# A change to a kernel

A Trainium2 kernel in Tile for eight cores. Each change is traced through the code before it is run; then its result is given, and at the end why.

## The inputs

From the reference program:

~~~python
kernel_name = 'mk_xattn_ffn_d1_seqx_r8_41d876'
~~~

The reference program's inputs, by name, type and shape, before any split over the cores:

~~~text
x: bfloat16 [4, 256, 256]
ctx_1024: bfloat16 [4, 256, 128]
L0_xattn_in_proj_w: bfloat16 [256, 128]
L0_xattn_conv_w: bfloat16 [256, 4]
L0_xattn_conv_b: bfloat16 [256]
L0_xattn_x_proj_w: bfloat16 [40, 256]
L0_xattn_dt_proj_w: bfloat16 [256, 8]
L0_xattn_dt_proj_b: bfloat16 [256]
L0_xattn_A_log: bfloat16 [256, 16]
L0_xattn_D: bfloat16 [256]
L0_ffn_wg: bfloat16 [8, 256]
L0_ffn_gate_w: bfloat16 [8, 256, 512]
L0_ffn_up_w: bfloat16 [8, 256, 512]
L0_ffn_down_w: bfloat16 [8, 512, 256]
L0_ffn_shared_gate_w: bfloat16 [256, 512]
L0_ffn_shared_up_w: bfloat16 [256, 512]
L0_ffn_shared_down_w: bfloat16 [512, 256]
~~~

## The kernel

This version passes the check below.

~~~python
import numpy as np
import ml_dtypes
import concourse.bass as bass
import concourse.tile as tile
from concourse import mybir
BF = mybir.dt.bfloat16
F32 = mybir.dt.float32
AF = mybir.ActivationFunctionType
ALU = mybir.AluOpType
GROUPS = [list(range(8))]
def input_shard_spec():
    return {
        "ctx_1024": (("core_b", "hbm"), None, None),
        "L0_xattn_dt_proj_w": ("core_a", None),
        "L0_xattn_dt_proj_b": ("core_a",),
        "L0_xattn_A_log": ("core_a", None),
        "L0_xattn_D": ("core_a",),
    }
def _consts():
    p = np.arange(128)
    m = np.arange(128)
    sel = (p[:, None, None] % 32 == 8 * np.arange(4)[None, :, None] + m[None, None, :] // 16)
    win = np.arange(248)[None, :] == 120 + m[:, None] // 16
    parts = [sel.reshape(128, 512), win]
    return np.concatenate([a.astype(np.float32) for a in parts], axis=1).astype(ml_dtypes.bfloat16)
def kernel(tc, ins, outs):
    nc = tc.nc
    x, ctx = ins["x"], ins["ctx_1024"]
    out = outs[0]
    c_sel = nc.inline_tensor(_consts(), name="kconst_b")
    with tc.sbuf_pool(name="c", bufs=1) as cp, tc.sbuf_pool(name="w", bufs=1) as wp, tc.sbuf_pool(
        name="s", bufs=1
    ) as sp, tc.psum_pool(name="pa", bufs=3) as pa, tc.psum_pool(name="pb", bufs=2) as pb, tc.psum_pool(
        name="pm", bufs=1
    ) as pm, tc.manual_schedule():
        body(tc, nc, ins, x, ctx, out, c_sel, cp, wp, sp, pa, pb, pm)
def body(tc, nc, ins, x, ctx, out, c_sel, cp, wp, sp, pa, pb, pm):
    V, S, G, T, Q = nc.vector, nc.scalar, nc.gpsimd, nc.tensor, nc.sync
    NU = 4
    cw = sp.tile([128, 2, 4], BF, name="cw")
    ipw = sp.tile([128, 2, 128], BF, name="ipw")
    ctxn = sp.tile([128, 2, 128], BF, name="ctxn")
    cvb = sp.tile([128, 2], BF, name="cvb")
    zr = sp.tile([128, 256], BF, name="zr")
    xk = [sp.tile([64, 256], BF, name=f"xk{c}") for c in range(2)]
    dtl = sp.tile([8, 256], BF, name="dtl")
    xbc = sp.tile([128, 2, 256], BF, name="xbc")
    dtw = sp.tile([128, 8], BF, name="dtw")
    alog = sp.tile([128, 16], BF, name="alog")
    dtb = sp.tile([128, 1], BF, name="dtb")
    dD = sp.tile([128, 1], BF, name="dD")
    wgn = sp.tile([8, 256], BF, name="wgn")
    csel = cp.tile([128, 760], BF, name="csel")
    ident = cp.tile([128, 128], BF, name="ident")
    id32 = cp.tile([128, 128], F32, name="id32")
    xpw = ins["L0_xattn_x_proj_w"]
    S.preload_act_table_set("silu_and_others")
    Q.dma_start(out=cw[:], in_=ins["L0_xattn_conv_w"].rearrange("(k p) d -> p k d", p=128))
    Q.dma_start(out=ipw[:], in_=ins["L0_xattn_in_proj_w"].rearrange("(k p) d -> p k d", p=128))
    Q.dma_start(out=ctxn[:], in_=ctx[0].rearrange("(k p) d -> p k d", p=128))
    Q.dma_start(out=dtl[:], in_=xpw[0:8, :])
    for i in range(2):
        Q.dma_start(
            out=xbc[:, i, :], in_=xpw[8 + 16 * i : 24 + 16 * i, :].unsqueeze(0).to_broadcast([8, 16, 256])
        )
    Q.dma_start(out=csel[:], in_=c_sel[:, :])
    Q.dma_start(out=wgn[:], in_=ins["L0_ffn_wg"][:, :])
    pid = nc.partition_id()
    h = pid // 4
    S.dma_start(out=zr[:], in_=x.rearrange("b l c -> (b l) c")[bass.ds((pid % 4) * 256 + (pid // 4) * 128, 128), :])
    for c in range(2):
        S.dma_start(out=xk[c][:], in_=x[:, bass.ds(pid * 16 + 128 * c, 16), :])
    G.memset(ident[:], 0.0)
    G.affine_select(
        out=ident[:], in_=ident[:], compare_op=ALU.not_equal, fill=1.0, base=0, pattern=[[-1, 128]],
        channel_multiplier=1,
    )
    G.dma_start(out=cvb[:], in_=ins["L0_xattn_conv_b"].rearrange("(k p) -> p k", p=128))
    G.dma_start(out=dtw[:], in_=ins["L0_xattn_dt_proj_w"][:, :])
    G.dma_start(out=dtb[:], in_=ins["L0_xattn_dt_proj_b"][:].unsqueeze(1))
    G.dma_start(out=alog[:], in_=ins["L0_xattn_A_log"][:, :])
    G.dma_start(out=dD[:], in_=ins["L0_xattn_D"][:].unsqueeze(1))
    sel = csel[:, 0:512]
    win = csel[:, 512:760]
    gw = wp.tile([128, 9, 2, 512], BF, name="gw")
    uw = wp.tile([128, 9, 2, 512], BF, name="uw")
    dw = wp.tile([128, 9, 4, 256], BF, name="dw")
    def load(t, n, pat, e0, e1):
        if e0 == 8:
            Q.dma_start(out=t[:, 8], in_=ins[f"L0_ffn_shared_{n}_w"].rearrange(pat[2:], p=128))
        else:
            Q.dma_start(out=t[:, e0:e1], in_=ins[f"L0_ffn_{n}_w"][e0:e1].rearrange(pat, p=128))
    GP, DP = "e (k p) i -> p e k i", "e (k p) i -> p e k i"
    GP1, DP1 = "  (k p) i -> p k i", "  (k p) i -> p k i"
    load(gw, "gate", GP1, 8, 9)
    load(uw, "up", GP1, 8, 9)
    for e in range(0, 8, 2):
        load(gw, "gate", GP, e, e + 2)
    for e in range(0, 6, 2):
        load(uw, "up", GP, e, e + 2)
    warm = cp.tile([128, 256], BF, name="warm")
    V.memset(warm[:], 0.0)
    pwm = pm.tile([128, 256], F32, name="pwm", tag="misc")
    def keep_warm(n):
        for _ in range(n):
            T.matmul(pwm[:], lhsT=warm[:, 0:128], rhs=warm[:], start=True, stop=True)
    keep_warm(9)
    ctxT = sp.tile([128, 259], BF, name="ctxT")
    V.memset(ctxT[:, 0:3], 0.0)
    dA = [[sp.tile([128, 4, 130], F32, name=f"dA{c}{q}") for q in range(NU)] for c in range(2)]
    dBu = [[sp.tile([128, 4, 130], BF, name=f"dBu{c}{q}") for q in range(NU)] for c in range(2)]
    hs = [[sp.tile([128, 4, 130], F32, name=f"hs{c}{q}") for q in range(NU)] for c in range(2)]
    hc = [[sp.tile([128, 4, 128], BF, name=f"hc{c}{q}") for q in range(NU)] for c in range(2)]
    dub = [[sp.tile([128, 4, 128], BF, name=f"dub{c}{q}") for q in range(NU)] for c in range(2)]
    eps = cp.tile([128, 1], F32, name="eps")
    nhalf = cp.tile([128, 1], F32, name="nhalf")
    V.memset(eps[:], 1e-5)
    V.memset(nhalf[:], -0.5)
    for c in range(2):
        for q in range(NU):
            V.memset(dA[c][q][:, :, 0:2], 0.0)
            V.memset(dBu[c][q][:, :, 0:2], 0.0)
    V.tensor_copy(id32[:], ident[:])
    cw32 = sp.tile([128, 4], F32, name="cw32")
    diag = sp.tile([128, 2, 4, 128], BF, name="diag")
    wk = sp.tile([128, 2, 4, 128], BF, name="wk")
    V.tensor_copy(cw32[:], cw[:, 1, :])
    for i, k in ((0, 0), (0, 1), (0, 2), (0, 3), (1, 0)):
        V.tensor_scalar(
            out=diag[:, i, k, :], in0=ident[:], scalar1=cw[:, i, k : k + 1], scalar2=None, op0=ALU.mult
        )
    for k in range(1, 4):
        S.activation(diag[:, 1, k, :], ident[:], AF.Copy, scale=cw32[:, k : k + 1])
    pw = [pa.tile([128, 512], F32, name="pw", tag="a") for _ in range(2)]
    T.matmul(pw[0][:], lhsT=ipw[:, 0, :], rhs=diag[:, 0].rearrange("p k e -> p (k e)"), start=True, stop=True)
    T.matmul(pw[1][:], lhsT=ipw[:, 1, :], rhs=diag[:, 1].rearrange("p k e -> p (k e)"), start=True, stop=True)
    pt = pb.tile([128, 2, 128], BF, name="pt", tag="b")
    for i in range(2):
        T.transpose(pt[:, i, :], ctxn[:, i, :], ident[:])
    ptd = pb.tile([8, 128], BF, name="ptd", tag="b")
    T.transpose(ptd[:], dtw[:], ident[:])
    wkf = wk[:].rearrange("p a k e -> p a (k e)")
    V.tensor_copy(wkf[:, 0, 0:256], pw[0][:, 0:256])
    S.copy(wkf[:, 0, 256:512], pw[0][:, 256:512])
    V.tensor_copy(ctxT[:, 3:259], pt[:].rearrange("p k d -> p (k d)"))
    S.copy(wkf[:, 1, 0:256], pw[1][:, 0:256])
    V.tensor_copy(wkf[:, 1, 256:512], pw[1][:, 256:512])
    dtwT = sp.tile([8, 128], BF, name="dtwT")
    V.tensor_copy(dtwT[:], ptd[:])
    pu = pa.tile([128, 2, 256], F32, name="pu", tag="a")
    for i in range(2):
        for k in range(4):
            T.matmul(pu[:, i, :], lhsT=wk[:, i, k, :], rhs=ctxT[:, k : k + 256], start=(k == 0), stop=(k == 3))
    u = sp.tile([128, 2, 256], BF, name="u")
    for i in range(2):
        S.activation(u[:, i, :], pu[:, i, :], AF.Silu, bias=cvb[:, i : i + 1])
    S.preload_act_table_set("natural_log_exp_and_others")
    pwd = pb.tile([128, 2, 128], F32, name="pwd", tag="b")
    for k in range(2):
        T.matmul(pwd[:, k, :], lhsT=dtl[:, k * 128 : (k + 1) * 128], rhs=dtwT[:], start=True, stop=True)
    ptb = pa.tile([128, 4, 128], BF, name="ptb", tag="a")
    for i in range(2):
        for k in range(2):
            T.transpose(ptb[:, 2 * i + k, :], xbc[:, i, k * 128 : (k + 1) * 128], ident[:])
    wdt = sp.tile([128, 2, 128], BF, name="wdt")
    V.tensor_copy(wdt[:], pwd[:])
    wbc = sp.tile([128, 2, 2, 128], BF, name="wbc")
    V.tensor_copy(wbc[:].rearrange("p a b c -> p (a b c)"), ptb[:].rearrange("p a b -> p (a b)"))
    A = sp.tile([128, 16], F32, name="A")
    S.activation(A[:], alog[:], AF.Exp)
    selA = sp.tile([128, 32, 16], BF, name="selA")
    um = sp.tile([128, 256], BF, name="um")
    pd = pb.tile([128, 256], F32, name="pd", tag="b")
    for k in range(2):
        T.matmul(pd[:], lhsT=wdt[:, k, :], rhs=u[:, k, :], start=(k == 0), stop=(k == 1))
    pbc = pa.tile([128, 2, 256], F32, name="pbc", tag="a")
    for i in range(2):
        for k in range(2):
            T.matmul(pbc[:, i, :], lhsT=wbc[:, i, k, :], rhs=u[:, k, :], start=(k == 0), stop=(k == 1))
    dm = sp.tile([128, 256], F32, name="dm")
    de = sp.tile([128, 256], F32, name="de")
    dl = sp.tile([128, 256], F32, name="dl")
    bc = sp.tile([128, 2, 256], BF, name="bc")
    delta = sp.tile([128, 256], BF, name="delta")
    du = sp.tile([128, 256], BF, name="du")
    CS = [slice(0, 128), slice(128, 256)]
    V.tensor_scalar(out=dm[:, CS[0]], in0=pd[:, CS[0]], scalar1=dtb[:], scalar2=40.0, op0=ALU.add, op1=ALU.min)
    V.tensor_copy(um[:], u[:].rearrange("p k l -> p (k l)")[:, bass.ds(h * 256, 256)])
    V.tensor_scalar(out=dm[:, CS[1]], in0=pd[:, CS[1]], scalar1=dtb[:], scalar2=40.0, op0=ALU.add, op1=ALU.min)
    S.activation(de[:, CS[0]], dm[:, CS[0]], AF.Exp)
    S.activation(dl[:, CS[0]], de[:, CS[0]], AF.Ln, bias=1.0)
    S.activation(de[:, CS[1]], dm[:, CS[1]], AF.Exp)
    S.activation(dl[:, CS[1]], de[:, CS[1]], AF.Ln, bias=1.0)
    V.tensor_tensor(
        selA[:], sel.rearrange("p (r n) -> p r n", n=16), A[:].unsqueeze(1).to_broadcast([128, 32, 16]), op=ALU.mult
    )
    V.tensor_copy(bc[:, 0, :], pbc[:, 0, :])
    for c in range(2):
        V.scalar_tensor_tensor(delta[:, CS[c]], pd[:, CS[c]], dtb[:], dl[:, CS[c]], op0=ALU.add, op1=ALU.max)
        V.tensor_tensor(du[:, CS[c]], delta[:, CS[c]], um[:, CS[c]], op=ALU.mult)
    units = [(c, q) for c in range(2) for q in range(NU)]
    def feed(c, q):
        cs = CS[c]
        qs = slice(32 * q, 32 * q + 32)
        pA = pa.tile([128, 4, 128], F32, name="pA", tag="a")
        pB = pb.tile([128, 4, 128], F32, name="pB", tag="b")
        for r in range(4):
            T.matmul(
                pA[:, r, :], lhsT=selA[qs, 8 * r : 8 * r + 8, :].rearrange("p a n -> p (a n)"), rhs=delta[qs, cs],
                start=True, stop=True,
            )
        for r in range(4):
            T.matmul(pB[:, r, :], lhsT=sel[qs, 128 * r : 128 * r + 128], rhs=du[qs, cs], start=True, stop=True)
        S.activation(dA[c][q][:, :, 2:130], pA[:], AF.Exp, scale=-1.0)
        if (c, q) == (0, 0):
            dub[0][0] = pB
        else:
            S.copy(dub[c][q][:], pB[:])
    def drive(c, q):
        V.tensor_tensor(
            dBu[c][q][:, :, 2:130], dub[c][q][:],
            bc[:, 0, CS[c]].unsqueeze(1).to_broadcast([128, 4, 128]), op=ALU.mult,
        )
    def scan(c, q):
        V.tensor_tensor_scan(
            hs[c][q][:].rearrange("p a l -> p (a l)"), dA[c][q][:].rearrange("p a l -> p (a l)"),
            dBu[c][q][:].rearrange("p a l -> p (a l)"), 0.0, op0=ALU.mult, op1=ALU.add,
        )
    def readout(c, q):
        if c == 0:
            G.tensor_copy(dBu[1][q][:, :, 1:2], hs[0][q][:, :, 129:130])
        G.tensor_tensor(
            hc[c][q][:], hs[c][q][:, :, 2:130], bc[:, 1, CS[c]].unsqueeze(1).to_broadcast([128, 4, 128]), op=ALU.mult
        )
    pys = {}
    def fold(c, q):
        if q == 0:
            pys[c] = pm.tile([128, 128], F32, name="py", tag="py")
            T.matmul(pys[c][:], lhsT=diagD[:], rhs=um[:, CS[c]], start=True, stop=False)
        for r in range(4):
            g = 4 * q + r
            T.matmul(
                pys[c][:], lhsT=win[:, 120 - 8 * g : 248 - 8 * g], rhs=hc[c][q][:, r, :], start=False, stop=(g == 15)
            )
    X = [sp.tile([128, 8, 16], F32, name=f"X{c}") for c in range(2)]
    F = [sp.tile([128, 4, 256], BF, name=f"F{c}") for c in range(2)]
    sz = sp.tile([128, 256], F32, name="sz")
    diagD = sp.tile([128, 128], BF, name="diagD")
    yg = [sp.tile([128, 128], F32, name=f"yg{c}") for c in range(2)]
    def gate(c):
        V.tensor_tensor(yg[c][:], pys[c][:], sz[:, CS[c]], op=ALU.mult)
    def exchange(c):
        with tc.collective(replica_groups=GROUPS, shared_outs=[X[c][:]], sems=1) as cc:
            (rs,) = cc.sems
            n = cc.remote_dma_broadcast_einops(
                X[c][:], yg[c][:], remote_sem=rs, rearrange="R p (S a) -> S p R a"
            )
            cc.wait_inc(rs, n, acquire=[X[c][:]])
    feed(0, 0)
    drive(0, 0)
    feed(0, 1)
    scan(0, 0)
    G.tensor_scalar(out=diagD[:], in0=ident[:], scalar1=dD[:], scalar2=None, op0=ALU.mult)
    V.tensor_copy(bc[:, 1, :], pbc[:, 1, :])
    readout(0, 0)
    feed(0, 2)
    drive(0, 1)
    drive(0, 2)
    scan(0, 1)
    feed(0, 3)
    zst = sp.tile([128, 6], F32, name="zst")
    zmv = sp.tile([128, 2], F32, name="zmv")
    V.bn_stats(zst[:], zr[:])
    V.bn_aggr(zmv[:], zst[:])
    zve = sp.tile([128, 1], F32, name="zve")
    zrs = sp.tile([128, 1], F32, name="zrs")
    G.tensor_tensor(zve[:], zmv[:, 1:2], eps[:], op=ALU.add)
    G.tensor_tensor(zrs[:], zve[:], nhalf[:], op=ALU.pow)
    readout(0, 1)
    drive(0, 3)
    scan(0, 2)
    readout(0, 2)
    zn = sp.tile([128, 256], F32, name="zn")
    V.tensor_scalar(out=zn[:], in0=zr[:], scalar1=zmv[:, 0:1], scalar2=zrs[:], op0=ALU.subtract, op1=ALU.mult)
    ze = sp.tile([128, 256], F32, name="ze")
    zl = sp.tile([128, 256], F32, name="zl")
    zs = sp.tile([128, 256], F32, name="zs")
    feed(1, 0)
    S.activation(ze[:], zn[:], AF.Exp, scale=-1.0)
    S.activation(zl[:], ze[:], AF.Ln, bias=1.0)
    S.activation(zs[:], zl[:], AF.Exp, scale=-1.0)
    fold(0, 0)
    scan(0, 3)
    V.tensor_tensor(sz[:], zn[:], zs[:], op=ALU.mult)
    readout(0, 3)
    feed(1, 1)
    fold(0, 1)
    fold(0, 2)
    drive(1, 0)
    scan(1, 0)
    drive(1, 1)
    feed(1, 2)
    pwg = pb.tile([128, 2, 8], BF, name="pwg", tag="b")
    for k in range(2):
        T.transpose(pwg[:, k, :], wgn[:, k * 128 : (k + 1) * 128], ident[0:8, 0:8])
    wgT = sp.tile([128, 2, 8], F32, name="wgT")
    fold(0, 3)
    gate(0)
    readout(1, 0)
    exchange(0)
    V.tensor_copy(wgT[:], pwg[:])
    V.memset(dw[0:1, 8, 0, 0:1], 0.0)
    load(uw, "up", GP, 6, 8)
    load(dw, "down", DP1, 8, 9)
    load(dw, "down", DP, 0, 2)
    load(dw, "down", DP, 2, 4)
    feed(1, 3)
    st = {}
    def ln_stats(c):
        ptx = pm.tile([64, 256], F32, name="ptx", tag="misc")
        Xk = X[c][:].rearrange("p (k b) a -> p k (b a)", k=2)
        for k in range(2):
            cols = slice(128 * k, 128 * k + 128)
            T.matmul(ptx[:, cols], lhsT=ident[0:64, 0:64], rhs=xk[c][:, cols], start=True, stop=False)
            T.matmul(ptx[:, cols], lhsT=Xk[:, k, :], rhs=id32[:], start=False, stop=True)
        Xb = sp.tile([128, 2, 64], BF, name=f"Xb{c}")
        G.tensor_copy(Xb[:], Xk)
        s6 = sp.tile([64, 6], F32, name=f"s6{c}")
        mv = sp.tile([64, 2], F32, name=f"mv{c}")
        V.bn_stats(s6[:], ptx[:])
        V.bn_aggr(mv[:], s6[:])
        rstd = sp.tile([64, 1], F32, name=f"rstd{c}")
        if c == 0:
            lv = sp.tile([64, 1], F32, name="lv")
            S.activation(lv[:], mv[:, 1:2], AF.Ln, bias=eps[0:64, :])
            S.activation(rstd[:], lv[:], AF.Exp, scale=-0.5)
            S.preload_act_table_set("silu_and_others")
        else:
            ve = sp.tile([64, 1], F32, name="ve")
            G.tensor_tensor(ve[:], mv[:, 1:2], eps[0:64, :], op=ALU.add)
            G.tensor_tensor(rstd[:], ve[:], nhalf[0:64, :], op=ALU.pow)
        st[c] = dict(ptx=ptx, Xb=Xb, mv=mv, rstd=rstd)
    def ln_apply(c):
        d = st[c]
        xt = sp.tile([64, 256], F32, name=f"xt{c}")
        V.tensor_scalar(
            out=xt[:], in0=d["ptx"][:], scalar1=d["mv"][:, 0:1], scalar2=d["rstd"][:], op0=ALU.subtract, op1=ALU.mult
        )
        pxh = pm.tile([128, 2, 64], F32, name="pxh", tag="misc")
        for k in range(2):
            T.transpose(pxh[:, k, :], xt[:, 128 * k : 128 * k + 128], id32[0:64, 0:64])
        d["xb"] = xb = sp.tile([128, 2, 64], BF, name=f"xb{c}")
        xh = sp.tile([128, 2, 64], F32, name=f"xh{c}")
        V.tensor_copy(xb[:], pxh[:])
        S.copy(xh[:], pxh[:])
        d["xtb"] = xtb = sp.tile([64, 256], BF, name=f"xtb{c}")
        G.tensor_copy(xtb[:], xt[:])
        pl = pm.tile([64, 8], F32, name="pl", tag="misc")
        d["pl"] = pl
        for k in range(2):
            T.matmul(pl[:], lhsT=xh[:, k, :], rhs=wgT[:, k, :], start=(k == 0), stop=(k == 1))
    def route(c):
        d = st[c]
        pl = d["pl"]
        lg = sp.tile([64, 8], F32, name=f"lg{c}")
        V.tensor_copy(lg[:], pl[:])
        m8 = sp.tile([64, 8], F32, name=f"m8{c}")
        V.max(m8[:], lg[:])
        nb = sp.tile([64, 1], F32, name=f"nb{c}")
        V.tensor_scalar(out=nb[:], in0=m8[:, 0:1], scalar1=m8[:, 1:2], scalar2=-0.5, op0=ALU.add, op1=ALU.mult)
        th = sp.tile([64, 8], F32, name=f"th{c}")
        S.activation(th[:], lg[:], AF.Tanh, bias=nb[:])
        mk = sp.tile([64, 8], F32, name=f"mk{c}")
        V.tensor_scalar(out=mk[:], in0=lg[:], scalar1=m8[:, 1:2], scalar2=0.5, op0=ALU.is_ge, op1=ALU.mult)
        we = sp.tile([64, 8], BF, name=f"we{c}")
        V.scalar_tensor_tensor(we[:], th[:], 1.0, mk[:], op0=ALU.add, op1=ALU.mult)
        wd = sp.tile([64, 8, 64], BF, name=f"wd{c}")
        d["wd"] = wd
        V.tensor_tensor(
            wd[:], ident[0:64, 0:64].unsqueeze(1).to_broadcast([64, 8, 64]),
            we[:].unsqueeze(2).to_broadcast([64, 8, 64]), op=ALU.mult,
        )
    def spread(c):
        d = st[c]
        d["xw"] = xw = sp.tile([128, 2, 8, 64], BF, name=f"xw{c}")
        for k in range(2):
            px = pb.tile([128, 8, 64], F32, name="px", tag="b")
            T.matmul(
                px[:].rearrange("p e t -> p (e t)"), lhsT=d["xtb"][:, 128 * k : 128 * k + 128],
                rhs=d["wd"][:].rearrange("p e t -> p (e t)"), start=True, stop=True,
            )
            if k == 0:
                S.copy(xw[:, k], px[:])
            else:
                V.tensor_copy(xw[:, k], px[:])
    SETS = ([8], [0, 1], [2, 3], [4, 5], [6, 7])
    def up(c, j, gate_side):
        d = st[c]
        es = SETS[j]
        ne = len(es)
        pool, tag, wt = (pa, "a", gw) if gate_side else (pb, "b", uw)
        p = pool.tile([128, 2, 4, 64], F32, name="ph", tag=tag)
        for i, e in enumerate(es):
            for f in range(4):
                for k in range(2):
                    xr = d["xb"][:, k, :] if gate_side or e == 8 else d["xw"][:, k, e, :]
                    T.matmul(
                        p[:, i, f, :], lhsT=wt[:, e, k, 128 * f : 128 * f + 128], rhs=xr, start=(k == 0), stop=(k == 1)
                    )
        if gate_side:
            d["sg", j] = sg = sp.tile([128, 2, 4, 64], BF, name=f"sg{c}{j}")
            S.activation(sg[:, 0:ne], p[:, 0:ne], AF.Silu)
        else:
            d["at", j] = at = sp.tile([128, 2, 4, 64], BF, name=f"at{c}{j}")
            V.tensor_tensor(at[:, 0:ne], d["sg", j][:, 0:ne], p[:, 0:ne], op=ALU.mult)
    def start_out(c):
        d = st[c]
        d["po"] = po = pm.tile([128, 128], F32, name="po", tag="po")
        for k in range(2):
            T.matmul(
                po[64 * k : 64 * k + 64, :], lhsT=d["Xb"][:, k, :], rhs=ident[:], start=True, stop=False,
                skip_group_check=True,
            )
            T.matmul(
                po[64 * k : 64 * k + 64, :], lhsT=ident[0:64, 0:64], rhs=xk[c][:, 128 * k : 128 * k + 128],
                start=False, stop=False, skip_group_check=True,
            )
    def down(c, j):
        d = st[c]
        po = d["po"]
        for i, e in enumerate(SETS[j]):
            for f in range(4):
                for k in range(2):
                    T.matmul(
                        po[64 * k : 64 * k + 64, :], lhsT=d["at", j][:, i, f, :],
                        rhs=dw[:, e, f, 128 * k : 128 * k + 128],
                        start=False, stop=(e == 7 and f == 3), skip_group_check=True,
                    )
    def finish(c):
        po = st[c]["po"]
        fo = sp.tile([128, 128], BF, name=f"fo{c}")
        V.tensor_copy(fo[:], po[:])
        with tc.collective(replica_groups=GROUPS, shared_outs=[F[c][:]], sems=1) as cc:
            (rs,) = cc.sems
            n = 0
            for k in range(2):
                n += cc.remote_dma_broadcast_einops(
                    F[c][:, :, 128 * k : 128 * k + 128], fo[64 * k : 64 * k + 64, :],
                    remote_sem=rs, repeat="R (b a) c -> S (R a) b c", sizes={"b": 4},
                )
            cc.wait_inc(rs, n, acquire=[F[c][:]])
        Q.dma_start(out=out[:, 128 * c : 128 * c + 128, :].rearrange("b p c -> p b c"), in_=F[c][:])
    scan(1, 1)
    fold(1, 0)
    drive(1, 2)
    readout(1, 1)
    scan(1, 2)
    drive(1, 3)
    ln_stats(0)
    readout(1, 2)
    scan(1, 3)
    fold(1, 1)
    readout(1, 3)
    ln_apply(0)
    up(0, 0, True)
    up(0, 0, False)
    up(0, 1, True)
    route(0)
    fold(1, 2)
    up(0, 2, True)
    fold(1, 3)
    gate(1)
    exchange(1)
    V.memset(dw[0:1, 4, 0, 0:1], 0.0)
    load(dw, "down", DP, 4, 6)
    load(dw, "down", DP, 6, 8)
    spread(0)
    up(0, 3, True)
    up(0, 1, False)
    up(0, 4, True)
    up(0, 2, False)
    ln_stats(1)
    up(0, 3, False)
    up(0, 4, False)
    ln_apply(1)
    start_out(0)
    for j in range(3):
        down(0, j)
    route(1)
    for j in range(3, 5):
        down(0, j)
    finish(0)
    spread(1)
    up(1, 0, True)
    up(1, 0, False)
    up(1, 1, True)
    up(1, 2, True)
    up(1, 1, False)
    up(1, 3, True)
    up(1, 2, False)
    up(1, 4, True)
    up(1, 3, False)
    up(1, 4, False)
    start_out(1)
    for j in range(5):
        down(1, j)
    finish(1)
~~~

## The check

Each version is built for the chip and then run in the instruction-level simulator with its race detector on. The run must end, and the outputs must be finite and agree with the reference within bounds. A version can fail by a data race, a semaphore race, a deadlock, NaN or inf, wrong values, a read of memory that it has not written, or a refusal by the build. The simulator fills memory that was never written with NaN and refuses most reads of bytes that still belong to an earlier tile. Tile gives a tile its slot at its first write; tiles of one tag take their slots in the order in which the code first writes them, while other ready work may be reordered; a deadlock over slots is found when the kernel is built.

## Change 1, to the kernel above

~~~diff
--- before.py
+++ after.py
@@ -54,6 +54,8 @@
     ident = cp.tile([128, 128], BF, name="ident")
     id32 = cp.tile([128, 128], F32, name="id32")
     xpw = ins["L0_xattn_x_proj_w"]
+    warm = cp.tile([128, 256], BF, name="warm")
+    V.memset(warm[:], 0.0)
     S.preload_act_table_set("silu_and_others")
     Q.dma_start(out=cw[:], in_=ins["L0_xattn_conv_w"].rearrange("(k p) d -> p k d", p=128))
     Q.dma_start(out=ipw[:], in_=ins["L0_xattn_in_proj_w"].rearrange("(k p) d -> p k d", p=128))
@@ -65,11 +67,10 @@
         )
     Q.dma_start(out=csel[:], in_=c_sel[:, :])
     Q.dma_start(out=wgn[:], in_=ins["L0_ffn_wg"][:, :])
-    pid = nc.partition_id()
-    h = pid // 4
-    S.dma_start(out=zr[:], in_=x.rearrange("b l c -> (b l) c")[bass.ds((pid % 4) * 256 + (pid // 4) * 128, 128), :])
+    pid = Q.partition_id()
+    Q.dma_start(out=zr[:], in_=x.rearrange("b l c -> (b l) c")[bass.ds((pid % 4) * 256 + (pid // 4) * 128, 128), :])
     for c in range(2):
-        S.dma_start(out=xk[c][:], in_=x[:, bass.ds(pid * 16 + 128 * c, 16), :])
+        Q.dma_start(out=xk[c][:], in_=x[:, bass.ds(pid * 16 + 128 * c, 16), :])
     G.memset(ident[:], 0.0)
     G.affine_select(
         out=ident[:], in_=ident[:], compare_op=ALU.not_equal, fill=1.0, base=0, pattern=[[-1, 128]],
@@ -98,13 +99,11 @@
         load(gw, "gate", GP, e, e + 2)
     for e in range(0, 6, 2):
         load(uw, "up", GP, e, e + 2)
-    warm = cp.tile([128, 256], BF, name="warm")
-    V.memset(warm[:], 0.0)
-    pwm = pm.tile([128, 256], F32, name="pwm", tag="misc")
+    pwm = pm.tile([128, 256], F32, name="pwm", tag="po")
     def keep_warm(n):
         for _ in range(n):
             T.matmul(pwm[:], lhsT=warm[:, 0:128], rhs=warm[:], start=True, stop=True)
-    keep_warm(9)
+    keep_warm(11)
     ctxT = sp.tile([128, 259], BF, name="ctxT")
     V.memset(ctxT[:, 0:3], 0.0)
     dA = [[sp.tile([128, 4, 130], F32, name=f"dA{c}{q}") for q in range(NU)] for c in range(2)]
@@ -120,6 +119,8 @@
         for q in range(NU):
             V.memset(dA[c][q][:, :, 0:2], 0.0)
             V.memset(dBu[c][q][:, :, 0:2], 0.0)
+    vpid = V.partition_id()
+    h = vpid // 4
     V.tensor_copy(id32[:], ident[:])
     cw32 = sp.tile([128, 4], F32, name="cw32")
     diag = sp.tile([128, 2, 4, 128], BF, name="diag")
@@ -133,10 +134,11 @@
         S.activation(diag[:, 1, k, :], ident[:], AF.Copy, scale=cw32[:, k : k + 1])
     pw = [pa.tile([128, 512], F32, name="pw", tag="a") for _ in range(2)]
     T.matmul(pw[0][:], lhsT=ipw[:, 0, :], rhs=diag[:, 0].rearrange("p k e -> p (k e)"), start=True, stop=True)
-    T.matmul(pw[1][:], lhsT=ipw[:, 1, :], rhs=diag[:, 1].rearrange("p k e -> p (k e)"), start=True, stop=True)
     pt = pb.tile([128, 2, 128], BF, name="pt", tag="b")
     for i in range(2):
         T.transpose(pt[:, i, :], ctxn[:, i, :], ident[:])
+    keep_warm(1)
+    T.matmul(pw[1][:], lhsT=ipw[:, 1, :], rhs=diag[:, 1].rearrange("p k e -> p (k e)"), start=True, stop=True)
     ptd = pb.tile([8, 128], BF, name="ptd", tag="b")
     T.transpose(ptd[:], dtw[:], ident[:])
     wkf = wk[:].rearrange("p a k e -> p a (k e)")
@@ -155,6 +157,14 @@
     for i in range(2):
         S.activation(u[:, i, :], pu[:, i, :], AF.Silu, bias=cvb[:, i : i + 1])
     S.preload_act_table_set("natural_log_exp_and_others")
+    zst = sp.tile([128, 6], F32, name="zst")
+    zmv = sp.tile([128, 2], F32, name="zmv")
+    V.bn_stats(zst[:], zr[:])
+    V.bn_aggr(zmv[:], zst[:])
+    zve = sp.tile([128, 1], F32, name="zve")
+    zrs = sp.tile([128, 1], F32, name="zrs")
+    G.tensor_tensor(zve[:], zmv[:, 1:2], eps[:], op=ALU.add)
+    G.tensor_tensor(zrs[:], zve[:], nhalf[:], op=ALU.pow)
     pwd = pb.tile([128, 2, 128], F32, name="pwd", tag="b")
     for k in range(2):
         T.matmul(pwd[:, k, :], lhsT=dtl[:, k * 128 : (k + 1) * 128], rhs=dtwT[:], start=True, stop=True)
@@ -195,9 +205,13 @@
         selA[:], sel.rearrange("p (r n) -> p r n", n=16), A[:].unsqueeze(1).to_broadcast([128, 32, 16]), op=ALU.mult
     )
     V.tensor_copy(bc[:, 0, :], pbc[:, 0, :])
+    S.copy(bc[:, 1, :], pbc[:, 1, :])
     for c in range(2):
         V.scalar_tensor_tensor(delta[:, CS[c]], pd[:, CS[c]], dtb[:], dl[:, CS[c]], op0=ALU.add, op1=ALU.max)
         V.tensor_tensor(du[:, CS[c]], delta[:, CS[c]], um[:, CS[c]], op=ALU.mult)
+        if c == 0:
+            zn = sp.tile([128, 256], F32, name="zn")
+            V.tensor_scalar(out=zn[:], in0=zr[:], scalar1=zmv[:, 0:1], scalar2=zrs[:], op0=ALU.subtract, op1=ALU.mult)
     units = [(c, q) for c in range(2) for q in range(NU)]
     def feed(c, q):
         cs = CS[c]
@@ -261,27 +275,16 @@
     feed(0, 1)
     scan(0, 0)
     G.tensor_scalar(out=diagD[:], in0=ident[:], scalar1=dD[:], scalar2=None, op0=ALU.mult)
-    V.tensor_copy(bc[:, 1, :], pbc[:, 1, :])
     readout(0, 0)
     feed(0, 2)
     drive(0, 1)
     drive(0, 2)
     scan(0, 1)
     feed(0, 3)
-    zst = sp.tile([128, 6], F32, name="zst")
-    zmv = sp.tile([128, 2], F32, name="zmv")
-    V.bn_stats(zst[:], zr[:])
-    V.bn_aggr(zmv[:], zst[:])
-    zve = sp.tile([128, 1], F32, name="zve")
-    zrs = sp.tile([128, 1], F32, name="zrs")
-    G.tensor_tensor(zve[:], zmv[:, 1:2], eps[:], op=ALU.add)
-    G.tensor_tensor(zrs[:], zve[:], nhalf[:], op=ALU.pow)
     readout(0, 1)
     drive(0, 3)
     scan(0, 2)
     readout(0, 2)
-    zn = sp.tile([128, 256], F32, name="zn")
-    V.tensor_scalar(out=zn[:], in0=zr[:], scalar1=zmv[:, 0:1], scalar2=zrs[:], op0=ALU.subtract, op1=ALU.mult)
     ze = sp.tile([128, 256], F32, name="ze")
     zl = sp.tile([128, 256], F32, name="zl")
     zs = sp.tile([128, 256], F32, name="zs")
@@ -289,9 +292,9 @@
     S.activation(ze[:], zn[:], AF.Exp, scale=-1.0)
     S.activation(zl[:], ze[:], AF.Ln, bias=1.0)
     S.activation(zs[:], zl[:], AF.Exp, scale=-1.0)
+    G.tensor_tensor(sz[:], zn[:], zs[:], op=ALU.mult)
     fold(0, 0)
     scan(0, 3)
-    V.tensor_tensor(sz[:], zn[:], zs[:], op=ALU.mult)
     readout(0, 3)
     feed(1, 1)
     fold(0, 1)
@@ -306,14 +309,9 @@
     wgT = sp.tile([128, 2, 8], F32, name="wgT")
     fold(0, 3)
     gate(0)
+    exchange(0)
     readout(1, 0)
-    exchange(0)
     V.tensor_copy(wgT[:], pwg[:])
-    V.memset(dw[0:1, 8, 0, 0:1], 0.0)
-    load(uw, "up", GP, 6, 8)
-    load(dw, "down", DP1, 8, 9)
-    load(dw, "down", DP, 0, 2)
-    load(dw, "down", DP, 2, 4)
     feed(1, 3)
     st = {}
     def ln_stats(c):
@@ -325,6 +323,16 @@
             T.matmul(ptx[:, cols], lhsT=Xk[:, k, :], rhs=id32[:], start=False, stop=True)
         Xb = sp.tile([128, 2, 64], BF, name=f"Xb{c}")
         G.tensor_copy(Xb[:], Xk)
+        if c == 0:
+            G.memset(uw[0:1, 6, 0, 0:1], 0.0)
+            load(uw, "up", GP, 6, 8)
+            load(dw, "down", DP1, 8, 9)
+            load(dw, "down", DP, 0, 2)
+            load(dw, "down", DP, 2, 4)
+        else:
+            G.memset(dw[0:1, 4, 0, 0:1], 0.0)
+            load(dw, "down", DP, 4, 6)
+            load(dw, "down", DP, 6, 8)
         s6 = sp.tile([64, 6], F32, name=f"s6{c}")
         mv = sp.tile([64, 2], F32, name=f"mv{c}")
         V.bn_stats(s6[:], ptx[:])
@@ -350,15 +358,17 @@
         for k in range(2):
             T.transpose(pxh[:, k, :], xt[:, 128 * k : 128 * k + 128], id32[0:64, 0:64])
         d["xb"] = xb = sp.tile([128, 2, 64], BF, name=f"xb{c}")
-        xh = sp.tile([128, 2, 64], F32, name=f"xh{c}")
+        d["xh"] = xh = sp.tile([128, 2, 64], F32, name=f"xh{c}")
         V.tensor_copy(xb[:], pxh[:])
         S.copy(xh[:], pxh[:])
         d["xtb"] = xtb = sp.tile([64, 256], BF, name=f"xtb{c}")
         G.tensor_copy(xtb[:], xt[:])
+    def logits(c):
+        d = st[c]
         pl = pm.tile([64, 8], F32, name="pl", tag="misc")
         d["pl"] = pl
         for k in range(2):
-            T.matmul(pl[:], lhsT=xh[:, k, :], rhs=wgT[:, k, :], start=(k == 0), stop=(k == 1))
+            T.matmul(pl[:], lhsT=d["xh"][:, k, :], rhs=wgT[:, k, :], start=(k == 0), stop=(k == 1))
     def route(c):
         d = st[c]
         pl = d["pl"]
@@ -452,18 +462,21 @@
         Q.dma_start(out=out[:, 128 * c : 128 * c + 128, :].rearrange("b p c -> p b c"), in_=F[c][:])
     scan(1, 1)
     fold(1, 0)
+    keep_warm(6)
     drive(1, 2)
     readout(1, 1)
     scan(1, 2)
     drive(1, 3)
     ln_stats(0)
     readout(1, 2)
+    fold(1, 1)
+    keep_warm(6)
     scan(1, 3)
-    fold(1, 1)
     readout(1, 3)
     ln_apply(0)
     up(0, 0, True)
     up(0, 0, False)
+    logits(0)
     up(0, 1, True)
     route(0)
     fold(1, 2)
@@ -471,9 +484,6 @@
     fold(1, 3)
     gate(1)
     exchange(1)
-    V.memset(dw[0:1, 4, 0, 0:1], 0.0)
-    load(dw, "down", DP, 4, 6)
-    load(dw, "down", DP, 6, 8)
     spread(0)
     up(0, 3, True)
     up(0, 1, False)
@@ -482,17 +492,19 @@
     ln_stats(1)
     up(0, 3, False)
     up(0, 4, False)
+    start_out(0)
+    for j in range(2):
+        down(0, j)
     ln_apply(1)
-    start_out(0)
-    for j in range(3):
+    for j in range(2, 4):
         down(0, j)
+    logits(1)
     route(1)
-    for j in range(3, 5):
-        down(0, j)
+    down(0, 4)
     finish(0)
-    spread(1)
     up(1, 0, True)
     up(1, 0, False)
+    spread(1)
     up(1, 1, True)
     up(1, 2, True)
     up(1, 1, False)
~~~

### Trace

1. Hunks in order.
- `warm` and its V memset move to the top.
- `pid` becomes `Q.partition_id()`, and the `zr` and `xk` DMAs move from S to Q.
- `pwm` changes from tag "misc" to tag "po" in `pm`, and 9 warm matmuls become 11.
- `vpid = V.partition_id()` now feeds `h`.
- `pw[1]`'s matmul moves behind the `pt` transposes and `keep_warm(1)`.
- The `zst`/`zmv`/`zve`/`zrs` chain moves ahead of `pwd`.
- `bc[:, 1]` is now copied by S, and `zn` moves into the delta loop.
- `sz` moves from V to G.
- `exchange(0)` goes ahead of `readout(1, 0)`.
- The late `uw`/`dw` loads and their memsets move into `ln_stats`, the memsets now on G.
- `logits` is split out of `ln_apply`, and `xh` is kept in `d`.
- Two `keep_warm(6)` calls appear, and `fold(1, 1)` precedes `scan(1, 3)`.
- The down, start_out and spread calls are reordered.

2. Registers. `pid` is read only in the `zr` and `xk` addresses, which are now all `Q.dma_start`. `h` is read only in `V.tensor_copy(um[:], ...bass.ds(h * 256, 256)])`, and it comes from a V value defined above it. No S instruction still uses either value. For pid 7, `zr` begins at row 3*256 + 128 = 896 and ends at 1024; `xk[1]` begins at 112 + 128 = 240 and ends at 256. The formulas are unchanged and in bounds. The body of the per-engine `partition_id` is not printed.

3. PSUM space. `pa` has 3 banks, `pb` 2, and `pm` the tags misc, py and po with one slot each, for 8 banks in all. `pwm` at 256 fp32 is 1 KiB and fits one bank. The total is unchanged.

4. Does the retagged `pwm` deadlock with `po`? With bufs=1, the first `po` write waits for the last access to `pwm`. The `keep_warm` calls are the 11, the 1, the 6 after `fold(1, 0)` and the 6 after `fold(1, 1)`. All precede `ln_apply(0)`, hence also `start_out(0)`, which is where `po` is created and first written. Nothing reads `pwm`, so no evacuation is needed, and all writers are on PE. `po` of c=1 waits for `V.tensor_copy(fo[:], po[:])` in `finish(0)`, which precedes `start_out(1)`. Had `pwm` stayed in "misc", the late calls would have crossed `ptx`; the tag change keeps them apart.

5. Do the warm matmuls damage an open accumulation? `keep_warm(6)` runs while `pys[1]` is open. The Trainium skill's PSUM page says `first_mm` clears bits only in the 2 KiB bank that it writes. `pwm` is in the po bank and `pys[1]` in the py bank, so the partial sums survive. The single warm matmul between `pw[0]` and `pw[1]` also uses its own bank.

6. Tags "a" and "b" at the start. First writes in "a" remain pw0, pw1, pu, ptb, pbc, pA and so on; in "b" they remain pt, ptd, pwd, pd, pB. Only the interleaving between the tags changed. `pw[1]` waits for `diag[:, 1]`, made by V and S without any read of `pt` or `pw`. No cycle arises.

7. The moved statistics. `eps` and `nhalf` are memset on V before `V.bn_stats(zst[:], zr[:])`; `zr` arrives through Q, whose earlier entries need nothing from this chain. G then computes `zve` and `zrs`, with only setup work ahead of it. V's `zn` in trip c=0 waits for `zrs`; trip c=1 does not rebuild it. V needs G and G needs only earlier V work. `zn` is written before `S.activation(ze[:], zn[:], ...)`.

8. Can `S.copy(bc[:, 1, :], pbc[:, 1, :])` collide with `V.tensor_copy(bc[:, 0, :], pbc[:, 0, :])`? Both read one bank, and the PSUM page counts reads against reads as a collision. The two accesses are to one tile, and Tile serializes same-bank accesses by two engines within a tensor. S therefore waits for V's copy. V's copy follows `selA`, which needs `A`, an earlier S activation; `delta` needs `dl`, also before the S copy. No loop. Both halves of `bc` are written before `drive(0, 0)` and `readout(0, 0)`. `pbc` is released earlier than before.

9. `G.tensor_tensor(sz[:], zn[:], zs[:])` has three SBUF fp32 operands, so G's lack of PSUM access is not involved. G's queue is readout(0,2), sz, readout(0,3). `sz` waits for `zs`, which on S follows feed(1,0). That feed needs pA slots freed by S itself and pB slots freed by `S.copy`; pB of (0,0) was freed by `drive(0, 0)`. PE reaches feed(1,0) before `fold(0, 0)`, so G is not needed for it. `gate(0)` reads `sz` later.

10. `exchange(0)` before `readout(1, 0)`. Its source `yg[0]` is written by `gate(0)` just above. Which engine carries the wait is not printed. If G does, every core still sends before waiting, and the send depends on fold(0,3), whose readout(0,3) is ahead on G. Hence no cross-core cycle either way.

11. The late loads. In `ln_stats(0)`, `G.memset(uw[0:1, 6, 0, 0:1], 0.0)` overlaps `load(uw, "up", GP, 6, 8)`, so that DMA waits for G. The readers come later: `up(0, 4, False)` uses experts 6 and 7, `down(0, 0)` expert 8, `down(0, 1)` 0 and 1, `down(0, 2)` 2 and 3. In `ln_stats(1)` the memset touches expert 4, inside load 4:6; `down(0, 3)` and `down(0, 4)` follow `ln_apply(1)`, later still. No `down` or `up` is traced before its load. Q may stall behind G's `Xb` copy, which waits for exchange(c); exchange(c) is issued ahead of those loads in both trips, so a stalled Q cannot hold back its own release.

12. Misc slots. The order is ptx0, pxh0, pl0, ptx1, pxh1, pl1. `xt` frees ptx0; `xb` and `xh` free pxh0; `lg` in route(0) frees pl0 before `ln_stats(1)`. For c=1, `logits(1)` follows `ln_apply(1)` and precedes `route(1)`. `d["xh"]` is set in `ln_apply`, and `wgT` is written before both. Between pxh0 and pl0 only `up(0, 0, ...)` intervenes, on tags a and b.

13. Is anything consumed too early after the reorder? `spread(1)` now follows `up(1, 0, *)`; that set is `[8]`, and `e == 8` selects `xb` on the up side, so `xw` is first read at `up(1, 1, False)`, after `spread(1)`. `start_out(0)` uses `Xb` and `xk[0]`, both ready. `down(0, 0)` and `down(0, 1)` use `at` tiles from earlier `up` calls. `fold(1, 1)` needs `readout(1, 1)`, traced above `scan(1, 2)`. pxh1 and pl1 land in the misc bank while `po` is open in its own bank.

14. Weighing. All memory moves are between existing tiles, and no new SBUF tile is added. The riskiest new access is `keep_warm(6)` writing `pwm` late; it is closed by `start_out(0)`, which creates `po` after the last warm call, and by the separate bank. Next is the S read of `pbc`, closed by Tile's same-bank ordering. The forecast is a pass; the residual doubt is the unprinted per-engine `partition_id`.

Verdict before the run: it passes the check (chance of passing: 87 in 100).

### Result

The version passed the check.

## Why change 1 passed

A near version deadlocked:

~~~text
concourse.bass_interp.DeadlockException: Deadlock detected!
Tile ptx_518 (needed by I-519, InstMatmult from kernel.py::322) is waiting for a slot of tag 'misc' of pool 'pm' (bufs=1); all of that tag's slots are held by pwm_168.
If the tiles on a line above must be live at the same time, raise bufs= for their tag or give some of them another tag.
Core 0, ins I-520, InstMatmult from kernel.py::323 deadlocked waiting for instruction I-519, InstMatmult from kernel.py::322 to start in instruction I-520
Core 0, ins I-521, InstMatmult from kernel.py::322 deadlocked waiting for instruction I-520, InstMatmult from kernel.py::323 to start in instruction I-521
[cut]
~~~

From that version to this one:

~~~diff
--- before.py
+++ after.py
@@ -100,5 +100,5 @@
     for e in range(0, 6, 2):
         load(uw, "up", GP, e, e + 2)
-    pwm = pm.tile([128, 256], F32, name="pwm", tag="misc")
+    pwm = pm.tile([128, 256], F32, name="pwm", tag="po")
     def keep_warm(n):
         for _ in range(n):
~~~

The rule that decides the case comes from the message and the pool line: with `bufs=1`, a tag's next tile waits until the tile that holds the slot is released, and release follows its last access.

The most fragile place is `pwm`, which change 1 keeps alive past the start by adding late `keep_warm` calls. The last stands after `fold(1, 1)`, behind `ln_stats(0)`, which first writes `ptx` of tag "misc".

The near version kept `tag="misc"`. `ptx_518` then waited for a slot held by `pwm_168`, while six writes of `pwm` stood behind the `ptx` matmuls. Both sets are TensorE matmuls under `tc.manual_schedule()`, so neither could go first. The message names the slot and its holder; that the second `keep_warm(6)` is the blocking use is read from the code.

Here `tag="po"` puts `pwm` in a slot whose next tile is `po`, first written in `start_out(0)`. All 24 warm matmuls (11 + 1 + 6 + 6) precede it, so `pwm` is released first, and `ptx` finds "misc" free. In the kernel before the change, `tag="misc"` was safe because `pwm` had only `keep_warm(9)` at the start, ahead of every `ptx`.

On a chip. No chip run of this version is shown, and a pass in the simulator leaves that open.

The trace in hindsight. The forecast was right, and step 4 decided it: it listed the four warm calls, placed them before `start_out(0)`, and noted that under "misc" they "would have crossed `ptx`", which is the near version's deadlock.



Step 10 left open which engine carries the exchange wait and argued that no cycle arises either way. `cc.wait_inc` here executes nothing and holds no engine, so neither branch was needed; later accesses of the buffer in `acquire=` wait. Step 2 rested on the unprinted body of the per-engine `partition_id`; the pass settles that doubt for the simulator.

To carry over. When a change adds late uses of a PSUM scratch tile under a one-slot tag, find its last use and check that it stands before the first write of the next tile of that tag, above all when the same in-order engine writes both.
